# Output projection after attention moved from float32 to float32r operands, with new aliased views for the head outputs and the folded output weights

A Trainium2 kernel in raw Bass, reviewed for correctness before it was run.

## The reference

~~~python
import numpy as np
import jax
import jax.numpy as jnp
def _softmax(x, axis=-1):
    return jax.nn.softmax(x, axis=axis)
def _gelu(x):
    return jax.nn.gelu(x, approximate=True)
def _silu(x):
    return jax.nn.silu(x)
def _sigmoid(x):
    return jax.nn.sigmoid(x)
def _layernorm(x, axis=-1, eps=1e-05):
    m = jnp.mean(x, axis=axis, keepdims=True)
    v = jnp.var(x, axis=axis, keepdims=True)
    return (x - m) / jnp.sqrt(v + eps)
def _scatter_add(tgt, idx, src, axis=0):
    return tgt.at[idx].add(src)
def _segment_sum(src, seg, n):
    return jax.ops.segment_sum(src, seg, n)
kernel_name = 'mk_adaln_d1_jaxref_r4_218331'
def setup_inputs(seed: int=0):
    np.random.seed(seed)
    _w = jnp.asarray
    def _L0_attn_setup():
        import jax, jax.numpy as jnp
        import numpy as np
        KEY_DIM = 16
        key = jax.random.key(seed)
        k1, k2, k3, k4, k5 = jax.random.split(key, 5)
        B, N, D, H, KD, VD = (2, 512, 256, 16, 16, 64)
        return {'x': jax.random.normal(k1, (B, N, D), dtype=jnp.float32), 'query_proj': jax.random.normal(k2, (H, KD, D), dtype=jnp.float32) * 0.02, 'key_proj': jax.random.normal(k3, (H, KD, D), dtype=jnp.float32) * 0.02, 'value_proj': jax.random.normal(k4, (H, VD, D), dtype=jnp.float32) * 0.02, 'output_proj': jax.random.normal(k5, (D, H, VD), dtype=jnp.float32) * 0.02}
    _L0_attn_in = _L0_attn_setup()
    def _L0_ffn_setup():
        import jax, jax.numpy as jnp
        import numpy as np
        BLOCK = 16
        _GRID = jnp.array([0.0, 0.5, 1.0, 1.5, 2.0, 3.0, 4.0, 6.0], dtype=jnp.float32)
        _MID = jnp.array([0.25, 0.75, 1.25, 1.75, 2.5, 3.5, 5.0], dtype=jnp.float32)
        def fp4_quant_dequant(x):
            shape = x.shape
            xb = x.reshape(shape[:-1] + (shape[-1] // BLOCK, BLOCK))
            scale = jnp.max(jnp.abs(xb), axis=-1, keepdims=True) / 6.0
            scale = jnp.maximum(scale, jnp.float32(1e-12))
            xn = xb / scale
            idx = jnp.searchsorted(_MID, jnp.abs(xn))
            q = _GRID[idx] * jnp.sign(xn) * scale
            return q.reshape(shape)
        def fp4_linear(x, w):
            xq = fp4_quant_dequant(x)
            wq = fp4_quant_dequant(w)
            return jnp.einsum('bsk,nk->bsn', xq, wq)
        key = jax.random.key(seed)
        k1, k2, k3, k4 = jax.random.split(key, 4)
        H, I = (256, 704)
        x = jax.random.normal(k1, (4, 1024, H), dtype=jnp.float32)
        w_gate = jax.random.normal(k2, (I, H), dtype=jnp.float32) * 0.02
        w_up = jax.random.normal(k3, (I, H), dtype=jnp.float32) * 0.02
        w_down = jax.random.normal(k4, (H, I), dtype=jnp.float32) * 0.02
        return {'x': x, 'w_gate': w_gate, 'w_up': w_up, 'w_down': w_down}
    _L0_ffn_in = _L0_ffn_setup()
    _L0_c = _w((lambda *s: np.random.randn(*s).astype(np.float32) * 0.05)(2, 256))
    _L0_wmod = _w((lambda *s: np.random.randn(*s).astype(np.float32) * 0.05)(256, 6 * 256) * 256 ** (-0.5))
    _d = {'L0_attn_x': _L0_attn_in['x'], 'L0_attn_query_proj': _L0_attn_in['query_proj'], 'L0_attn_key_proj': _L0_attn_in['key_proj'], 'L0_attn_value_proj': _L0_attn_in['value_proj'], 'L0_attn_output_proj': _L0_attn_in['output_proj'], 'L0_ffn_w_gate': _L0_ffn_in['w_gate'], 'L0_ffn_w_up': _L0_ffn_in['w_up'], 'L0_ffn_w_down': _L0_ffn_in['w_down'], 'L0_c': _L0_c, 'L0_wmod': _L0_wmod}
    _x0 = _d['L0_attn_x']
    _d['L0_attn_x'] = jax.random.normal(jax.random.fold_in(jax.random.key(seed), 1), (2, 2048, 256), dtype=_x0.dtype)
    del _x0
    return _d
def reference(L0_attn_x, L0_attn_query_proj, L0_attn_key_proj, L0_attn_value_proj, L0_attn_output_proj, L0_ffn_w_gate, L0_ffn_w_up, L0_ffn_w_down, L0_c, L0_wmod):
    def _L0_attn_ref(x, query_proj, key_proj, value_proj, output_proj):
        import jax, jax.numpy as jnp
        import numpy as np
        KEY_DIM = 16
        q = jnp.einsum('bnd,hkd->bnhk', x, query_proj)
        k = jnp.einsum('bnd,hkd->bnhk', x, key_proj)
        v = jnp.einsum('bnd,hvd->bnhv', x, value_proj)
        sim = jnp.einsum('bnkh,bmhk->bnhm', q, k)
        scale = jnp.asarray(1.0 / np.sqrt(KEY_DIM), dtype=sim.dtype)
        attn = jax.nn.softmax(sim * scale, axis=1)
        o = jnp.einsum('bnhm,bmhv->bnhv', attn, v)
        return jnp.einsum('bnhv,dhv->bnd', o, output_proj)
    def _L0_ffn_ref(x, w_gate, w_up, w_down):
        import jax, jax.numpy as jnp
        import numpy as np
        BLOCK = 16
        _GRID = jnp.array([0.0, 0.5, 1.0, 1.5, 2.0, 3.0, 4.0, 6.0], dtype=jnp.float32)
        _MID = jnp.array([0.25, 0.75, 1.25, 1.75, 2.5, 3.5, 5.0], dtype=jnp.float32)
        def fp4_quant_dequant(x):
            shape = x.shape
            xb = x.reshape(shape[:-1] + (shape[-1] // BLOCK, BLOCK))
            scale = jnp.max(jnp.abs(xb), axis=-1, keepdims=True) / 6.0
            scale = jnp.maximum(scale, jnp.float32(1e-12))
            xn = xb / scale
            idx = jnp.searchsorted(_MID, jnp.abs(xn))
            q = _GRID[idx] * jnp.sign(xn) * scale
            return q.reshape(shape)
        def fp4_linear(x, w):
            xq = fp4_quant_dequant(x)
            wq = fp4_quant_dequant(w)
            return jnp.einsum('bsk,nk->bsn', xq, wq)
        gate = fp4_linear(x, w_gate)
        y = fp4_linear(x, w_up)
        h = jax.nn.silu(gate) * y
        return fp4_linear(h, w_down)
    x = L0_attn_x
    mod = (_silu(L0_c) @ L0_wmod).reshape(L0_c.shape[0], 6, 1, -1)
    sa, ca, ga, sb, cb, gb = (mod[:, 0], mod[:, 1], mod[:, 2], mod[:, 3], mod[:, 4], mod[:, 5])
    ga = (2 * (ga >= 0) - 1) * jnp.maximum(jnp.abs(ga), 0.25)
    gb = (2 * (gb >= 0) - 1) * jnp.maximum(jnp.abs(gb), 0.25)
    h = _layernorm(x, axis=-1) * (1 + ca) + sa
    x = x + ga * _L0_attn_ref(h, L0_attn_query_proj, L0_attn_key_proj, L0_attn_value_proj, L0_attn_output_proj)
    h = _layernorm(x, axis=-1) * (1 + cb) + sb
    x = x + gb * _L0_ffn_ref(h, L0_ffn_w_gate, L0_ffn_w_up, L0_ffn_w_down)
    return x
_drawn_inputs = setup_inputs
def setup_inputs(seed=0):
    import zlib
    import numpy as np
    out = dict(_drawn_inputs(seed))
    spreads = {}
    factors = {'L0_attn_query_proj': 8.0,
     'L0_attn_key_proj': 8.0,
     'L0_attn_value_proj': 8.0,
     'L0_attn_output_proj': 8.0,
     'L0_ffn_w_gate': 7.731,
     'L0_ffn_w_up': 7.375,
     'L0_ffn_w_down': 7.314,
     'L0_c': 7.198,
     'L0_wmod': 7.369}
    for name, (base, spread) in spreads.items():
        noise = np.random.default_rng([zlib.crc32(name.encode()), seed]).standard_normal(out[name].shape)
        drawn = base * np.exp(spread * noise) if base else spread * noise
        out[name] = jnp.asarray(drawn.astype(out[name].dtype))
    for name, factor in factors.items():
        out[name] = (out[name] * factor).astype(out[name].dtype)
    return out
~~~

## The kernel before

This version passed the check below.

Parts that the change does not touch are left out, as marked.

~~~python
import concourse.bass as bass
from concourse import mybir
from contextlib import ExitStack
F32 = mybir.dt.float32
F16 = mybir.dt.float16
BF16 = mybir.dt.bfloat16
I32 = mybir.dt.int32
F32R = mybir.dt.float32r
ALU = mybir.AluOpType
ACT = mybir.ActivationFunctionType
AX = mybir.AxisListType
B, N, D, H, VD, F = 2, 2048, 256, 16, 64, 704
HV = H * VD
P = 128
NT = N // P
EPS = 1e-5
BELOW_ONE = 1.0 - 2.0 ** -24
SNAP = 1.5 * 2.0 ** 22
EXPONENT = 0x7F800000
SQUARE = (2.0 ** 23 / 12.0) ** 0.5
FLOOR = 5461.0 * 1024.0
LEAST = 1e-30
GROUP = 4
NG = NT // GROUP
JT = H * NT
JG = JT // GROUP
UNITS = 2 * JT
LAG = 7
ERING = 8
EARLY = 9
FCH = 6
TILES = B * NT
QUADS = TILES // GROUP
V_AT, E_AT = 98272, 163808
WV_AT, WO_AT, OST_AT, VP_AT, WGU_AT, WQ_AT, WK_AT = 90080, 81888, 73696, 67552, 56288, 54240, 52192
# ... lines 36 to 63 left out
def adaln_block(nc, x, cT, wmod, wq, wk, wv, wo, wgu, wd, out):
    ctx = ExitStack()
    with ctx:
        def sb(name, shape, dt=F32):
            return ctx.enter_context(nc.sbuf_tensor(name, shape, dt))
        def place(name, shape, at, dt=F32):
            return nc.alloc_sbuf_tensor_at(name, shape, dt, offset=at)
        def tally(name, step=1):
            return Tally(ctx.enter_context(nc.semaphore(name)), step)
        def own(name):
            return Own(ctx.enter_context(nc.semaphore(name)))
        pe, act, dve, pool, sp = nc.tensor, nc.scalar, nc.vector, nc.gpsimd, nc.sync
        qk_d = nc.dram_tensor("qk_parts", [B, 2, 2, 256, N], F16).ap()
        o_d = nc.dram_tensor("o_heads", [B, HV, N], F32).ap()
        rows_d = nc.dram_tensor("mod_rows", [4, B, D], F32).ap()
        v_sb = place("v_sb", [P, NT * HV], V_AT)
        e_sb = place("e_sb", [P, ERING * N], E_AT)
        stq = sb("stq", [P, 2, N // 2], F16)
        stk = sb("stk", [P, 2, N], F16)
        wq_hi = sb("wq_hi", [P, 2, 256], F32R)
        wk_hi = sb("wk_hi", [P, 2, 256], F32R)
        wq_s = place("wq_s", [P, 2, 256], WQ_AT)
        wk_s = place("wk_s", [P, 2, 256], WK_AT)
        wv_s = place("wv_s", [P, 2, HV], WV_AT)
        wo_s = place("wo_s", [P, 8, D], WO_AT)
        wguT = place("wguT", [P, 2, 2 * F], WGU_AT)
        wdT = sb("wdT", [P, FCH, D])
        ga = sb("ga", [P, B, D])
        gb = sb("gb", [P, B, D])
        sbr = sb("sbr", [P, B, D])
# ... lines 94 to 99 left out
        ident = sb("ident", [P, P])
        ost = place("ost", [P, 2, 1024], OST_AT)
        vp = place("vp", [P, 3, GROUP, 2, VD], VP_AT)
        nm = sb("nm", [P, 4, GROUP, 2])
        ssum = sb("ssum", [P, 4, GROUP, 2])
# ... lines 105 to 111 left out
        st6 = sb("st6", [P, NG, GROUP, 6])
        mv = sb("mv", [P, NG, GROUP, 2])
        ve = sb("ve", [P, NG, GROUP])
        rstd = sb("rstd", [P, NG, GROUP])
        mhalf = sb("mhalf", [P, GROUP])
        quarter4 = sb("quarter4", [P, 2, B])
        sc4 = sb("sc4", [P, 4, 2, B])
        qs = sb("qs", [P, 3, 88])
        constants = sb("constants", [P, 2])
        epsilon, zero = constants[:, 0:1], constants[:, 1:2]
        shifts = sb("shifts", [P, 4])
        nmean, shift = shifts[:, 0:2], shifts[:, 2:4]
        slot = [ctx.enter_context(nc.psum_tensor(f"slot{i}", [P, 1024], F32)) for i in range(3)]
        acc = ctx.enter_context(nc.psum_tensor("acc", [P, 1024], F32))
        quarter = [slot[2][:, 0:512], slot[2][:, 512:1024], acc[:, 0:512], acc[:, 512:1024]]
        def region(tensor, at, *shape):
            size = 1
            for s in shape:
                size *= s
            v = tensor[:, at:at + size]
            if len(shape) == 2:
                return v.rearrange("p (a b) -> p a b", b=shape[1])
            if len(shape) == 3:
                return v.rearrange("p (a b c) -> p a b c", b=shape[1], c=shape[2])
            return v
        def blocks(ap):
            return ap.rearrange("p (a b) -> p a b", b=16)
        def wide(ap, nb):
            return ap.unsqueeze(2).to_broadcast([P, nb, 16])
        wgu_r = region(v_sb, 13568, 11, D)
        wd_r = [region(v_sb, 10752, F), region(v_sb, 10752 + F, F)]
        w_xn = ost[:, :, :].rearrange("p a b -> p (a b)")[:, 0:1408]
        w_big = vp[:, :, :, :, :].rearrange("p a b c d -> p (a b c d)")[:, 0:1408]
        wm = region(v_sb, 4480, 2, 1536)
        mrow = region(v_sb, 12288, 4, D)
        tmp = region(v_sb, 10240, 2, D)
        x_v = region(v_sb, 0, NT, D)
        hT_at = [4096, 6144, 12288, 14336]
        hT = [region(e_sb, at, 2, 512) for at in hT_at]
        hT_lo = [place(f"hT_lo{g}", [P, 2, 512], E_AT + at * 4, F32R) for g, at in enumerate(hT_at)]
        hT_hi = [place(f"hT_hi{g}", [P, 2, 512], E_AT + (at + 1024) * 4, F32R) for g, at in enumerate(hT_at)]
        wq_lo = place("wq_lo", [P, 2, 256], WQ_AT, F32R)
        wk_lo = place("wk_lo", [P, 2, 256], WK_AT, F32R)
        wv_hi = place("wv_hi", [P, 2, HV], WO_AT, F32R)
        wv_lo = place("wv_lo", [P, 2, HV], WV_AT, F32R)
        xn_r = region(e_sb, 0, NG, GROUP, D)
        part_r = [e_sb[:, at:at + 2048].bitcast(F16).rearrange("p (r a n) -> p r a n", r=4, a=2) for at in (8192, 10240)]
        wsq = [region(e_sb, 12288, 2, 256), region(e_sb, 12800, 2, 256)]
        x_t = x.rearrange("(b t p) d -> b p t d", p=P, t=NT)
        out_t = out.rearrange("(t p) d -> t p d", p=P)
        wm_d = wmod.rearrange("(k p) n -> p k n", p=P)
        v_v = v_sb[:, :].rearrange("p (t n) -> p t n", n=HV)
        e_v = e_sb[:, :].rearrange("p (r n) -> p r n", n=N)
        o_r = region(v_sb, 0, 2, 8, 512)
        xi_r = region(v_sb, 8192, 2, GROUP, D)
        wob = [place("wob0", [P, 8, D], WV_AT), wo_s]
        wgu_hi = [place(f"wgu_hi{k}", [P, 2 * F], V_AT + (10240 + k * 1408) * 4, F32R) for k in range(2)]
        wgu_lo = place("wgu_lo", [P, 2, 2 * F], WGU_AT, F32R)
        wdb = [region(v_sb, 13056, FCH, D), region(e_sb, 10848, FCH, D)]
        wdb_lo = [place("wdb_lo0", [P, FCH, D], V_AT + 13056 * 4, F32R), place("wdb_lo1", [P, FCH, D], E_AT + 10848 * 4, F32R)]
        wdb_hi = [place("wdb_hi0", [P, FCH, D], VP_AT, F32R), place("wdb_hi1", [P, FCH, D], E_AT + 12384 * 4, F32R)]
        x2_r = region(e_sb, 0, 7, D)
        mix = region(e_sb, 1792, F + D)
        mix_n = region(e_sb, 2752, F + D)
        mix_sq = e_sb[:, 3712:4192].bitcast(BF16)
        mix_q = region(e_sb, 4192, 2, F + D)
        zx = region(e_sb, 6112, D)
        sg = region(e_sb, 7136, 2, F)
        outb = region(e_sb, 10080, 3, D)
        xqT_lo = place("xqT_lo", [P, 2, 2, P], E_AT + 6368 * 4, F32R)
        xqT_hi = place("xqT_hi", [P, 2, 2, P], WQ_AT, F32R)
        hqT_lo = place("hqT_lo", [P, 2, FCH, P], E_AT + 8544 * 4, F32R)
        hqT_hi = place("hqT_hi", [P, 2, FCH, P], OST_AT, F32R)
        gu = [slot[0], slot[1]]
        tp = slot[2]
        proj = [slot[i][:, 0:D] for i in range(3)] + [acc[:, 0:D]] * (TILES - 3)
        def mix_range(i):
            return 0 if 0 <= i - 3 < TILES else F, F + D if 0 <= i - 1 < TILES else F
        got_c, got_mod, got_mod2 = tally("got_c", 16), tally("got_mod", 16), tally("got_mod2", 16)
        got_qkw, got_wv, got_wo = tally("got_qkw", 32), tally("got_wv", 16), tally("got_wo", 16)
        got_gu, got_wd, rows_out, got_rows = tally("got_gu", 16), tally("got_wd", 32), tally("rows_out", 16), tally("got_rows", 64)
        got_x = [tally(f"got_x{g}", 16) for g in range(NG)]
        part_out = [[tally(f"part_out{p}_{r}", 16) for r in range(4)] for p in range(2)]
        stack_in = [tally(f"stack_in{s}", 128) for s in range(2)]
        o_out = [tally(f"o_out{s}", 32) for s in range(2)]
        o_in = [tally(f"o_in{s}", 32) for s in range(2)]
        out_out = [tally(f"out_out{s}", 16) for s in range(3)]
        made_ident, made_half, rstd_made, wv_low = tally("made_ident"), tally("made_half"), tally("rstd_made"), tally("wv_low")
        diff_made, vp_made = tally("diff_made"), tally("vp_made")
        wsq_made, root_made = tally("wsq_made"), tally("root_made")
        wo_folded, wd_folded, spread = tally("wo_folded"), tally("wd_folded"), tally("spread")
        input_made, in_scaled, hid_scaled = tally("input_made"), tally("in_scaled"), tally("hid_scaled")
        pool_own = own("pool_own")
        c_exp, wqk_high, wv_high, tok_out = tally("c_exp"), tally("wqk_high"), tally("wv_high"), tally("tok_out")
        part_high, v_act, gu_turned = tally("part_high"), tally("v_act"), tally("gu_turned")
        dn_turned, exped, cor_made, took_high = tally("dn_turned"), tally("exped"), tally("cor_made"), tally("took_high")
        wgu_high, wdb_high, xq_high, hq_high = tally("wgu_high"), tally("wdb_high"), tally("xq_high"), tally("hq_high")
        silu_made, mix_squared, zx_made = tally("silu_made"), tally("mix_squared"), tally("zx_made")
        c_silu, mod_cols, xn_made, var_made = tally("c_silu"), tally("mod_cols"), tally("xn_made"), tally("var_made")
        part_low, wqk_low, tok_low, v_dve = tally("part_low"), tally("wqk_low"), tally("tok_low"), tally("v_dve")
        most_made, ratio_made, even_made = tally("most_made"), tally("ratio_made"), tally("even_made")
        rows_read, rows_made, gu_quant, dn_quant = tally("rows_read"), tally("rows_made"), tally("gu_quant"), tally("dn_quant")
        maxed, took_low = tally("maxed"), tally("took_low")
        wgu_low, wdb_low, x2_made, moments = tally("wgu_low"), tally("wdb_low"), tally("x2_made"), tally("moments")
        var2_made, hid_mul, out_made = tally("var2_made"), tally("hid_mul"), tally("out_made")
        mix_normal, mix_added, mix_snapped = tally("mix_normal"), tally("mix_added"), tally("mix_snapped")
        xq_low, hq_low = tally("xq_low"), tally("hq_low")
        dve_own = own("dve_own")
        mod_mm, rows_mm, tok_turned, qk_mm = tally("mod_mm"), tally("rows_mm"), tally("tok_turned"), tally("qk_mm")
        v_mm, gu_turn, dn_turn, scored = tally("v_mm"), tally("gu_turn"), tally("dn_turn"), tally("scored")
        half_attended = tally("half_attended")
# ... lines 223 to 267 left out
        def load_head_tokens(q):
            b, r = divmod(q, NG)
            sp.dma_start(o_r[:, q % 2], o_d[b, :, r * 512:(r + 1) * 512].rearrange("(c p) n -> p c n", p=P)).then_inc(o_in[q % 2].sem, 16)
        def load_tokens(q):
            b, r = divmod(q, NG)
# ... lines 273 to 281 left out
        def sync_program():
# ... lines 283 to 289 left out
            for b in range(B):
# ... lines 291 to 310 left out
                for j in range(JT + LAG):
                    if j == NT and b == 0:
                        sp.wait_ge(*rows_out.past(0))
                        for v, t in enumerate((ga, sbr, cb1, gb)):
                            sp.dma_start(t[:, :, :], rows_d[v:v + 1].to_broadcast([P, B, D])).then_inc(got_rows.sem, 16)
                    if j == ERING and b == B - 1:
                        sp.wait_ge(*v_mm.past(2 * B * NT - 1))
                        sp.dma_start(wo_s[:, :, :], wo.rearrange("(k p) n -> p k n", p=P)).then_inc(got_wo.sem, 16)
                    if j == JT - 8 and b + 1 < B:
                        sp.wait_ge(*vp_made.past(b * JG + JG - 4))
# ... lines 321 to 346 left out
        def products(o, pairs):
            for n, (xl, xh, wl, wh) in enumerate(pairs):
                for m, (a, w) in enumerate(((xh, wh), (xh, wl), (xl, wh))):
                    mm = pe.matmul(o, a, w, start=(n == 0 and m == 0), stop=(n == len(pairs) - 1 and m == 2))
            return mm
        def turn_tokens(b, g):
            z = slot[g % 2]
# ... lines 354 to 362 left out
            for k in range(2):
                for i in range(GROUP):
                    mm = pe.transpose(z[:, k * 512 + i * P:k * 512 + (i + 1) * P],
                                      xn_r[:, g, i, k * P:(k + 1) * P], ident[:, :])
            mm.then_inc(tok_turned.sem)
        def take_quarter(b, kind, n):
            q, before = uses[b][kind, n]
# ... lines 370 to 378 left out
        def bounds():
            pe.wait_ge(*wsq_made.past(0))
            pe.wait_ge(*most_made.past(0))
            for o in range(2):
                for r in range(2):
                    at = 4 * o + 2 * r
                    for k in range(2):
                        mm = pe.matmul(slot[1][:, at:at + 2], wsq[o][:, k, r * P:(r + 1) * P], most[:, 0, k, :],
                                       start=(k == 0), stop=(k == 1))
            mm.then_inc(bound_mm.sem)
        def queries_keys(b, g, r):
            w_lo, w_hi = (wq_lo, wq_hi) if r < 2 else (wk_lo, wk_hi)
# ... lines 391 to 400 left out
        def mod_rows_pe():
            pe.wait_ge(*got_mod2.past(0))
            for n in range(2):
                o = take_quarter(0, "rows", n)
                for k in range(2):
                    mm = pe.matmul(o[0:B, :], sc4[:, 1, k, :], wm[:, k, 512 + n * 512:1024 + n * 512],
                                   start=(k == 0), stop=(k == 1))
                mm.then_inc(rows_mm.sem)
        def turn_gate_up():
            pe.wait_ge(*gu_quant.past(1))
            for n in range(6):
                k, lo = n // 3, n % 3 * 4
                o = take_quarter(0, "gu", n)
                for j in range(min(4, 11 - lo)):
                    mm = pe.transpose(o[:, j * P:(j + 1) * P], wgu_r[:, lo + j, k * P:(k + 1) * P], ident[:, :])
                mm.then_inc(gu_turn.sem)
        def turn_down():
            pe.wait_ge(*dn_quant.past(1))
            for n in range(4):
                dt, lo, m = n // 2, (0, 4)[n % 2], (4, 2)[n % 2]
                o = take_quarter(1, "dn", n)
                for j in range(m):
                    w = min(P, F - (lo + j) * P)
                    mm = pe.transpose(o[0:w, j * P:(j + 1) * P],
                                      wd_r[dt][:, (lo + j) * P:(lo + j) * P + w], ident[:, :])
                mm.then_inc(dn_turn.sem)
        def prepare_pe(b):
            if b == 0:
# ... lines 429 to 451 left out
        def scores(b, j, half):
# ... lines 453 to 457 left out
            if u >= 3:
                pe.wait_ge(*exped.past(b * UNITS + u - 3))
            elif s < 2:
                pe.wait_ge(*tok_out.past(b * NG + 2 + s))
            else:
                for q in range(2):
                    pe.wait_ge(*quarter_read(last_uses[b][q]))
            for c in range(2):
                for side in range(2):
                    mm = pe.matmul(slot[s][side * VD:(side + 1) * VD, c * 512:(c + 1) * 512],
                                   stk[c * 64:c * 64 + 64, h % 2, i * P + side * VD:i * P + (side + 1) * VD],
                                   stq[c * 64:c * 64 + 64, h % 2, half * 512:half * 512 + 512], start=True, stop=True)
            mm.then_inc(scored.sem)
        def attend(b, n):
            pair, step = divmod(n, 4)
            j = 2 * pair + step % 2
            last = step >= 2
            h, i = divmod(j, NT)
            g, gi = divmod(j, GROUP)
            if step == 0 and gi == 0:
                pe.wait_ge(*vp_made.past(b * JG + g))
            if step == 0 and i == 0 and h:
                pe.wait_ge(*took_low.past(b * H + h - 1))
                pe.wait_ge(*took_high.past(b * H + h - 1))
            elif step == 0 and i == 0:
                for q in range(2, 4):
                    pe.wait_ge(*quarter_read(last_uses[b][q]))
            if step == 2:
                pe.wait_ge(*half_attended.past(b * JT // 2 + pair))
            for side in range(2):
                c = (pair + last + side) % 2
                rows = slice(side * 64, side * 64 + 64)
                for half in range(2):
                    n0 = half * 1024 + c * 512
                    mm = pe.matmul(acc[half * VD:(half + 1) * VD, c * 512:(c + 1) * 512], vp[rows, g % 3, gi, half, :],
                                   e_v[rows, j % ERING, n0:n0 + 512], start=(i == 0 and not last),
                                   stop=(i == NT - 1 and last))
            if step == 1:
                mm.then_inc(half_attended.sem)
            if last:
                mm.then_inc(attended.sem)
        def project(i):
            q, r = divmod(i, GROUP)
            b = i // NT
            if r == 0:
                pe.wait_ge(*o_in[q % 2].past(q // 2))
            if i == 0:
                pe.wait_ge(*wo_folded.past(15))
            if i < 3:
                pe.wait_ge(*exped.past(B * UNITS - 1))
            elif i == 3:
                pe.wait_ge(*took_low.past(B * H - 1))
            else:
                pe.wait_ge(*x2_made.past(i - 1))
            for c in range(8):
                mm = pe.matmul(proj[i], o_r[:, q % 2, c, r * P:(r + 1) * P], wob[b][:, c, :],
                               start=(c == 0), stop=(c == 7))
            mm.then_inc(proj_mm.sem)
        def turn_x(i):
            pe.wait_ge(*in_scaled.past(i))
            if i:
                pe.wait_ge(*xq_low.past(i - 1))
            else:
                pe.wait_ge(*took_high.past(B * H - 1))
            for k in range(2):
                mm = pe.transpose(acc[:, 768 + k * P:768 + (k + 1) * P],
                                  mix_q[:, (i + 1) % 2, F + k * P:F + (k + 1) * P], ident[:, :])
            mm.then_inc(x_turned.sem)
        def down(i):
            b = i // NT
            pe.wait_ge(*hq_low.past(i))
            if i % NT == 0:
                pe.wait_ge(*wdb_low.past(b))
            if i:
                pe.wait_ge(*out_made.past(i - 1))
            products(acc[:, 512:512 + D], [(hqT_lo[:, i % 2, c, :], hqT_hi[:, i % 2, c, :], wdb_lo[b][:, c, :],
                                            wdb_hi[b][:, c, :]) for c in range(FCH)]).then_inc(down_mm.sem)
        def turn_h(i):
            pe.wait_ge(*hid_scaled.past(i))
            if i:
                pe.wait_ge(*hq_low.past(i - 1))
            else:
                pe.wait_ge(*x2_made.past(2))
            for c in range(FCH):
                mm = pe.transpose(tp[:, c * P:(c + 1) * P], mix_q[:, (i + 3) % 2, c * P:(c + 1) * P], ident[:, :])
            mm.then_inc(h_turned.sem)
        def gate_up(i):
            pe.wait_ge(*xq_low.past(i))
            if i:
                pe.wait_ge(*hid_mul.past(i - 1))
                pe.wait_ge(*silu_made.past(i - 1))
            else:
                pe.wait_ge(*wgu_low.past(1))
                pe.wait_ge(*x2_made.past(1))
            for w in range(2):
                for c in range(2):
                    n0 = w * F + c * 352
                    mm = products(gu[w][:, c * 512:c * 512 + 352],
                                  [(xqT_lo[:, i % 2, k, :], xqT_hi[:, i % 2, k, :], wgu_lo[:, k, n0:n0 + 352],
                                    wgu_hi[k][:, n0:n0 + 352]) for k in range(2)])
                mm.then_inc((up_mm if w else gate_mm).sem)
        def tensor_program():
            pe.wait_ge(*got_mod.past(0))
            pe.wait_ge(*c_silu.past(0))
            for j in range(4):
                for k in range(2):
                    mm = pe.matmul(slot[2][:, 2 * j:2 * j + 2], wm[:, k, j * P:(j + 1) * P], sc4[:, 1, k, :],
                                   start=(k == 0), stop=(k == 1))
            mm.then_inc(mod_mm.sem)
            for b in range(B):
                prepare_pe(b)
# ... lines 569 to 782 left out
        def normalise(b, g):
# ... lines 784 to 786 left out
            for i in range(GROUP):
                ins = dve.tensor_scalar(xn_r[:, g, i, :], x_v[:, g * GROUP + i, :], mv[:, g, i, 0:1],
                                        rstd[:, g, i:i + 1], ALU.subtract, ALU.mult)
            ins.then_inc(xn_made.sem)
        def low_tokens(b, g):
            dve.wait_ge(*tok_out.past(b * NG + g))
            low(dve, hT_lo[g][:, :, :], hT[g], hT_hi[g][:, :, :]).then_inc(tok_low.sem)
        def weight_step(b, n):
# ... lines 795 to 807 left out
            elif s == 1:
                ins = dve.tensor_scalar(scale, amax, 1.0 / 6.0, 1e-12, ALU.mult, ALU.max)
            elif s == 2:
                ins = dve.reciprocal(inv, scale)
            elif s == 3:
                ins = dve.scalar_tensor_tensor(blocks(xn), blocks(src), BELOW_ONE, wide(inv, nb), ALU.mult, ALU.mult)
            elif s == 4:
                ins = dve.tensor_scalar(big.bitcast(I32), xn.bitcast(I32), EXPONENT, None, ALU.bitwise_and)
            elif s == 5:
                ins = dve.tensor_scalar(big, big, 1.0, SNAP, ALU.max, ALU.mult)
            elif s == 6:
                ins = dve.tensor_tensor(xn, xn, big, ALU.add)
            elif s == 7:
                ins = dve.tensor_tensor(xn, xn, big, ALU.subtract)
            else:
                dve.tensor_tensor(blocks(src), blocks(xn), wide(scale, nb), ALU.mult).then_inc((dn_quant if b else gu_quant).sem)
                return
            settle(ins)
        def mod_rows_dve():
            for n in range(2):
# ... lines 828 to 835 left out
                sign, size = tmp[0:B, 0, :], tmp[0:B, 1, :]
                settle(dve.tensor_scalar(sign, src, 0.0, 2.0, ALU.is_ge, ALU.mult))
                dve.scalar_tensor_tensor(size, sign, -1.0, src, ALU.add, ALU.mult).then_inc(rows_read.sem)
                dve.wait_ge(*rows_read.past(n))
                settle(dve.tensor_scalar(size, size, 0.25, None, ALU.max))
                dve.scalar_tensor_tensor(gate, sign, -1.0, size, ALU.add, ALU.mult).then_inc(rows_made.sem)
                dve.wait_ge(*rows_made.past(n))
        def level():
# ... lines 844 to 846 left out
            settle(dve.reciprocal(even[:, 1], bound[:, 1]))
            dve.tensor_tensor(bound[:, 0], bound[:, 0], even[:, 1], ALU.mult).then_inc(ratio_made.sem)
            dve.wait_ge(*root_made.past(0))
            settle(dve.tensor_scalar(bound[:, 0].bitcast(I32), bound[:, 1].bitcast(I32), EXPONENT, None, ALU.bitwise_and))
            dve.reciprocal(even[:, 1], bound[:, 0])
            dve.tensor_scalar(even[:, 0], bound[:, 0], 0.25, None, ALU.mult).then_inc(even_made.sem)
            dve.wait_ge(*even_made.past(0))
        def part_dve(b, g, r):
            n = (b * NG + g) * 4 + r
            dve.wait_ge(*part_high.past(n))
            dve.scalar_tensor_tensor(part_r[g % 2][:, r, 1, :], quarter_of(b, "qk", n), even[:, r // 2, r % 2, b:b + 1],
                                     part_r[g % 2][:, r, 0, :], ALU.mult, ALU.subtract).then_inc(part_low.sem)
        def take_values_dve(b, i):
            tile = b * NT + i
# ... lines 861 to 942 left out
        def token_moments(i):
# ... lines 944 to 946 left out
            if r == 0:
                dve.wait_ge(*o_in[q % 2].past(q // 2))
            dve.tensor_tensor(x2, xi_r[:, q % 2, r, :], proj[i], ALU.add).then_inc(x2_made.sem)
            dve.wait_ge(*x2_made.past(i))
            dve.bn_stats(st6[:, 0, 0, :], x2).then_inc(moments.sem)
# ... lines 952 to 955 left out
        def hidden_product(i):
            dve.wait_ge(*up_mm.past(i))
            dve.wait_ge(*silu_made.past(i))
            dve.tensor_tensor(mix[:, 0:F].rearrange("p (a b) -> p a b", b=352),
                              sg[:, i % 2, :].rearrange("p (a b) -> p a b", b=352),
                              gu[1][:, :].rearrange("p (a b) -> p a b", b=512)[:, :, 0:352], ALU.mult).then_inc(hid_mul.sem)
        def mix_normalise(i):
            lo, hi = mix_range(i)
# ... lines 964 to 972 left out
            if i >= 4:
                dve.wait_ge(*hid_scaled.past(i - 4))
            settle(dve.tensor_scalar(scale, amax, 1.0 / 6.0, 1e-12, ALU.mult, ALU.max))
            settle(dve.reciprocal(inv, scale))
            dve.scalar_tensor_tensor(blocks(mix_n[:, lo:hi]), blocks(mix[:, lo:hi]), BELOW_ONE, wide(inv, b1 - b0),
                                     ALU.mult, ALU.mult).then_inc(mix_normal.sem)
        def mix_snap(i):
            lo, hi = mix_range(i)
# ... lines 981 to 996 left out
            if i >= 3:
                dve.wait_ge(*out_out[i % 3].past(i // 3 - 1))
            dve.tensor_tensor(outb[:, i % 3, :], x2_r[:, i % 7, :], acc[:, 512:512 + D], ALU.add).then_inc(out_made.sem)
        def split_down_dve(b):
            dve.wait_ge(*wdb_high.past(b))
            low(dve, wdb_lo[b][:, :, :], wdb[b][:, :, :], wdb_hi[b][:, :, :]).then_inc(wdb_low.sem)
        def vector_program():
            dve.wait_ge(*got_c.past(0))
            dve.wait_ge(*c_exp.past(0))
            settle(dve.tensor_scalar(sc4[:, 2], sc4[:, 1], 1.0, None, ALU.add))
            settle(dve.reciprocal(sc4[:, 3], sc4[:, 2]))
            dve.tensor_tensor(sc4[:, 1], sc4[:, 0], sc4[:, 3], ALU.mult).then_inc(c_silu.sem)
            stats(0, 0)
            normalise(0, 0)
            stats(0, 1)
            dve.wait_ge(*mod_mm.past(0))
            dve.tensor_copy(sa[:, :, :], slot[2][:, 0:4].rearrange("p (k b) -> p k b", b=B))
            dve.tensor_scalar(a1[:, :, :], slot[2][:, 4:8].rearrange("p (k b) -> p k b", b=B),
                              1.0, None, ALU.add).then_inc(mod_cols.sem)
            dve.wait_ge(*mod_cols.past(0))
            dve.scalar_tensor_tensor(most[:, 0], a1[:, :, :], float(D), a1[:, :, :], ALU.mult, ALU.mult)
            settle(dve.tensor_tensor(most[:, 1], sa[:, :, :], sa[:, :, :], ALU.mult))
            dve.tensor_tensor(most[:, 0], most[:, 0], most[:, 1], ALU.add).then_inc(most_made.sem)
            for b in range(B):
                prepare_dve(b)
                attend_dve(b)
            token_moments(2)
            for i in range(2, TILES + 5):
                if 3 <= i < TILES + 3:
                    hidden_product(i - 3)
                if i <= TILES + 2:
                    mix_normalise(i)
                if i <= TILES + 1:
                    low_x(i - 2)
                if 4 <= i < TILES + 4:
                    low_h(i - 4)
                if i >= 5:
                    finish(i - 5)
                if i + 1 < TILES:
                    token_moments(i + 1)
                if i <= TILES + 2:
                    mix_snap(i)
                if i == 3:
                    split_down_dve(0)
                if i == NT:
                    split_down_dve(1)
        def inverse_root(b, g):
            pool.wait_ge(*var_made.past(b * NG + g))
            if b == 0 and g == 0:
                pool.wait_ge(*made_half.past(0))
            pool.tensor_tensor(rstd[:, g, :], ve[:, g, :], mhalf[:, :], ALU.pow).then_inc(rstd_made.sem)
        def fold_wo(b, c):
            if b == 0 and c == 0:
                pool.wait_ge(*got_wo.past(0))
                pool.wait_ge(*got_rows.past(0))
            pool.tensor_tensor(wob[b][:, c, :], wo_s[:, c, :], ga[:, b, :], ALU.mult).then_inc(wo_folded.sem)
        def fold_wd(b, c):
            if b == 0 and c == 0:
                pool.wait_ge(*dn_turned.past(5))
            pool.tensor_tensor(wdb[b][:, c, :], wdT[:, c, :], gb[:, b, :], ALU.mult).then_inc(wd_folded.sem)
        def prepare_pool(b):
            if b == 0:
                inverse_root(0, 1)
                pool.wait_ge(*ratio_made.past(0))
                pool.tensor_tensor(bound[:, 1], bound[:, 0], quarter4[:, :, :], ALU.pow).then_inc(root_made.sem)
                for g in range(2, NG):
                    inverse_root(b, g)
                pool.wait_ge(*wv_high.past(0))
                for k in range(2):
                    for c in range(0, HV, 256):
                        ins = low(pool, wv_lo[:, k, c:c + 256], wv_s[:, k, c:c + 256], wv_hi[:, k, c:c + 256])
                ins.then_inc(wv_low.sem)
        def attend_pool(b):
            for j in range(JT + LAG):
                g = j // GROUP - 1
                s = g % 4
                if j % GROUP == 0 and GROUP <= j <= JT:
                    pool.wait_ge(*cor_made.past(b * JG + g))
                    sem, n = pool_own.next()
                    pool.tensor_tensor(wsum[:, s], cor[:, s], ssum[:, s], ALU.mult).then_inc(sem)
                    pool.wait_ge(sem, n)
                    sem, n = pool_own.next()
                    pool.tensor_tensor(tot[:, s, :], wsum[:, s, :, 0], wsum[:, s, :, 1], ALU.add).then_inc(sem)
                    pool.wait_ge(sem, n)
                    sem, n = pool_own.next()
                    pool.tensor_tensor(rtot[:, s, :], tot[:, s, :], mone[:, :], ALU.pow).then_inc(sem)
                    pool.wait_ge(sem, n)
                    h, i0 = divmod(GROUP * g, NT)
                    sem, n = pool_own.next()
                    pool.tensor_tensor(fac[:, s], cor[:, s], rtot[:, s, :].unsqueeze(2).to_broadcast([P, GROUP, 2]),
                                       ALU.mult).then_inc(sem)
                    pool.wait_ge(sem, n)
                    if g >= 3:
                        pool.wait_ge(*attended.past(b * JT + GROUP * (g - 3) + GROUP - 1))
                    if h == 0:
                        pool.wait_ge(*v_act.past(b * NT + i0 + GROUP - 1))
                        pool.wait_ge(*v_dve.past(b * NT + i0 + GROUP - 1))
                    if g == 0:
                        pool.wait_ge(*(dn_quant if b else gu_quant).past(1))
                    pool.tensor_tensor(
                        vp[:, g % 3],
                        v_v[:, i0:i0 + GROUP, h * VD:(h + 1) * VD].unsqueeze(2).to_broadcast([P, GROUP, 2, VD]),
                        fac[:, s].unsqueeze(3).to_broadcast([P, GROUP, 2, VD]), ALU.mult).then_inc(vp_made.sem)
                if j % GROUP == GROUP - 1 and j < JT:
                    g, s = j // GROUP, j // GROUP % 4
                    pool.wait_ge(*maxed.past(b * UNITS + 2 * j + 1))
                    if g >= 4:
                        pool.wait_ge(*cor_made.past(b * JG + g - 4))
                    pool.tensor_tensor(dlt[:, s, :, 0], nm[:, s, :, 1], nm[:, s, :, 0], ALU.subtract)
                    sem, n = pool_own.next()
                    pool.tensor_tensor(dlt[:, s, :, 1], nm[:, s, :, 0], nm[:, s, :, 1], ALU.subtract).then_inc(sem)
# ... lines 1108 to 1120 left out
        def inverse_root2(i):
# ... lines 1122 to 1131 left out
            pool.wait_ge(sem, n)
            pool.tensor_tensor(shift[:, t], nmean[:, t], rstd[:, i % 2, 0:1], ALU.mult).then_inc(rstd2_made.sem)
        def spread_input(i):
            pool.wait_ge(*zx_made.past(i))
            pool.tensor_tensor(zx, zx, cb1[:, i // NT, :], ALU.mult).then_inc(spread.sem)
            pool.wait_ge(*spread.past(i))
            if i:
                pool.wait_ge(*mix_normal.past(i - 1))
            pool.tensor_tensor(mix[:, F:F + D], zx, sbr[:, i // NT, :], ALU.add).then_inc(input_made.sem)
        def scale_mix(i):
# ... lines 1142 to 1145 left out
            if hi > F:
                if i >= 3:
                    pool.wait_ge(*x_turned.past(i - 3))
                pool.tensor_tensor(blocks(mix_q[:, i % 2, F:hi]), blocks(mix_n[:, F:hi]), wide(qs[:, 1, 44:60], 16),
                                   ALU.mult).then_inc(in_scaled.sem)
            if lo == 0:
                pool.tensor_tensor(blocks(mix_q[:, i % 2, 0:F]), blocks(mix_n[:, 0:F]), wide(qs[:, 1, 0:44], 44),
                                   ALU.mult).then_inc(hid_scaled.sem)
        def gpsimd_program():
            pool.memset(ident[:, :], 0.0).then_inc(made_ident.sem)
# ... lines 1156 to 1165 left out
            pool.wait_ge(*got_qkw.past(0))
            pool.tensor_tensor(wsq[0], wq_s[:, :, :], wq_s[:, :, :], ALU.mult)
            pool.tensor_tensor(wsq[1], wk_s[:, :, :], wk_s[:, :, :], ALU.mult).then_inc(wsq_made.sem)
            for b in range(B):
                prepare_pool(b)
# ... lines 1171 to 1188 left out
_OUT = (B * N, D)
def kernel(**inputs):
# ... lines 1191 to 1208 left out
    for name, v in laid.items():
        v = _np.ascontiguousarray(v)
        arrays[f"in_{name}"] = v
        args.append(nc.dram_tensor(f"in_{name}", v.shape, _mybir.dt.from_np(v.dtype), kind="ExternalInput").ap())
    args.append(nc.dram_tensor("out_0", _OUT, _mybir.dt.float32, kind="ExternalOutput").ap())
# ... lines 1214 to 1217 left out
~~~

## The change

The output projection multiplies the attention heads by the gate-folded output weights in float32. The change runs those matmuls on float32r operands, so that each output tile needs one fast pass per contraction chunk. The head tokens are viewed through a float32r tensor placed over the buffer the DMA fills. The GpSimd fold now writes the weights directly as float32r, while the schedule, addresses and semaphores stay as they were.

~~~diff
--- before.py
+++ after.py
@@ -163,8 +163,10 @@
         v_v = v_sb[:, :].rearrange("p (t n) -> p t n", n=HV)
         e_v = e_sb[:, :].rearrange("p (r n) -> p r n", n=N)
         o_r = region(v_sb, 0, 2, 8, 512)
         xi_r = region(v_sb, 8192, 2, GROUP, D)
+        o_rr = place("o_rr", [P, 2, 8, 512], V_AT, F32R)
+        wob_r = [place("wob_r0", [P, 8, D], WV_AT, F32R), place("wob_r1", [P, 8, D], WO_AT, F32R)]
         wob = [place("wob0", [P, 8, D], WV_AT), wo_s]
         wgu_hi = [place(f"wgu_hi{k}", [P, 2 * F], V_AT + (10240 + k * 1408) * 4, F32R) for k in range(2)]
         wgu_lo = place("wgu_lo", [P, 2, 2 * F], WGU_AT, F32R)
         wdb = [region(v_sb, 13056, FCH, D), region(e_sb, 10848, FCH, D)]
@@ -509,9 +511,9 @@
                 pe.wait_ge(*took_low.past(B * H - 1))
             else:
                 pe.wait_ge(*x2_made.past(i - 1))
             for c in range(8):
-                mm = pe.matmul(proj[i], o_r[:, q % 2, c, r * P:(r + 1) * P], wob[b][:, c, :],
+                mm = pe.matmul(proj[i], o_rr[:, q % 2, c, r * P:(r + 1) * P], wob_r[b][:, c, :],
                                start=(c == 0), stop=(c == 7))
             mm.then_inc(proj_mm.sem)
         def turn_x(i):
             pe.wait_ge(*in_scaled.past(i))
@@ -1048,9 +1050,9 @@
         def fold_wo(b, c):
             if b == 0 and c == 0:
                 pool.wait_ge(*got_wo.past(0))
                 pool.wait_ge(*got_rows.past(0))
-            pool.tensor_tensor(wob[b][:, c, :], wo_s[:, c, :], ga[:, b, :], ALU.mult).then_inc(wo_folded.sem)
+            pool.tensor_tensor(wob_r[b][:, c, :], wo_s[:, c, :], ga[:, b, :], ALU.mult).then_inc(wo_folded.sem)
         def fold_wd(b, c):
             if b == 0 and c == 0:
                 pool.wait_ge(*dn_turned.past(5))
             pool.tensor_tensor(wdb[b][:, c, :], wdT[:, c, :], gb[:, b, :], ALU.mult).then_inc(wd_folded.sem)
~~~

## The check

The check is the build for the chip, then a run in the instruction-level simulator with its race detector on. The run must end, and the outputs must be finite and agree with the reference within bounds. The ways it can end:

A. it passes
B. a data race: two accesses to the same memory (SBUF, PSUM or DRAM) that nothing orders, a PSUM bank conflict among them
C. a semaphore race: a wait that different increments can meet, or an increment or clear that is not ordered with a wait and can change what the wait sees
D. deadlock or hang: instructions wait on each other for ever, whether the build finds the cycle, the simulator stops, or the run times out
E. NaN or inf turns up in an output or on the way
F. wrong values: finite, but they differ from the reference by more than the check allows
G. a read of memory that was never written or still holds another tile's data, or an access out of bounds
H. the build refuses the kernel: no space, an operand or instruction that the hardware rules do not allow, or a check of the builder such as low-precision accumulation
I. the chip stops the program with an error

## The review, before the run

**Addresses and bounds.** `o_rr` is `[P, 2, 8, 512]` at `V_AT`, which is 8192 words or 32768 bytes per partition. It lies inside `v_sb` (65536 bytes, 98272 to 163808) and matches `region(v_sb, 0, 2, 8, 512)` element for element. `wob_r[0]` at `WV_AT` takes 8192 bytes and ends at 98272, exactly where `v_sb` starts. `wob_r[1]` at `WO_AT` ends at 90080, and `wo_s` has the same address. No byte moves.

**Order of accesses.** The head loads still increment `o_in`, and PE still waits on `o_in[q % 2].past(q // 2)`. The folds still increment `wo_folded`, and PE waits on `wo_folded.past(15)`, which is 16 increments for two batches of eight chunks. The fold for batch 1 is elementwise in place over `wo_s`, as before. Both operands keep their bytes, so no new race or semaphore pairing arises. Only the matmul gets shorter, and every consumer waits on `proj_mm`.

**PSUM.** `proj[i]` is still 256 columns in one bank, with `start=(c == 0)` and `stop=(c == 7)`. The trn2 PSUM page says float32r matmuls force the column group. These outputs span all 128 partitions from partition 0, so nothing spills. `down` already issues the same shape, a 128-column stationary and 256 moving columns in float32r. Both operands become float32r together.

**Initialised memory.** No instruction writes through `o_rr`. The bytes come from `load_head_tokens`, which writes `o_r`. By address they are written, so NaN fill is not a danger.

**Build rules.** Every other float32r operand visible here is written by an engine through a float32r tensor, such as `hT_lo`, `wgu_lo` and `wdb_lo`. `o_rr` is filled by a float32 DMA through another handle, so its values are never rounded to float32r. The DMA page says a float32r destination always casts and that casts need GpSimd, so the sync queue could not have written it as float32r. A rule on producers could refuse this. A rule that follows handles would find no offending writer. The passing version already has float32 writes over the bytes of its float32r aliases, which makes a purely address-based rule unlikely. This stays a real risk.

**Numerics.** This is the least trusted place. The kernel treats float32r as a short format. `products` takes three products, `((xh, wh), (xh, wl), (xl, wh))`, for gate/up and down. The split is only worth its cost if one float32r holds about half a float32 mantissa. The new projection uses one product with no low parts:

- `fold_wo` rounds the weights on write and drops the residual.
- The heads are used unrounded or cut on read.

Assuming about 12 significant bits, the projection error is roughly 1e-4 of its size. The branch is not small, because `ga` has magnitude at least 0.25 and the projection weights are scaled by 8. The error in `x2` is therefore near 1e-4 of a row's spread, against a few 1e-6 before.

`x2` is normalised and then snapped to a 4-bit grid. In grid units a standard deviation is about 3.2, so the shift is about 3e-4. The density summed over the seven midpoints is about 1.3, giving roughly 3e-4 crossings per element. That is about 0.08 per 256-element row, or some 300 rows of 4096 with an input code flipped.

One flip moves gate and up by about 1.6%. That moves many of the 704 hidden codes, and the row's FFN output then changes by about 5%. With the FFN branch as large as the residual, the overall relative error is near 1.4%. The float32 projection gave a small fraction of that.

The exact constants are estimates and the bound is not shown. A loose aggregate bound would let it pass. Against that, the code keeps split or full-precision operands on every other path into the quantiser, and even in `down` after it, which points to little slack.

**Finiteness and hang.** Rounding makes no NaN or inf. No wait count changes.

Chances: A 0.33, B 0.01, C 0.01, D 0.01, E 0.01, F 0.41, G 0.02, H 0.19, I 0.01.

Forecast: F

## The result

The version read memory that it had not written, or went out of bounds.

~~~text
RuntimeError: Attempt to read data for sbuf tensor o_rr_70 (id: 61) accessed memory that's potentially conflicting with
  - v_sb_49 (line 70, 
~~~

## The repair

A later version passed the same check. Against the failing version:

~~~diff
--- before.py
+++ after.py
@@ -263,19 +263,19 @@
         def store_head(b, h):
             s = h % 2
             sp.wait_ge(*took_low.past(b * H + h))
             sp.wait_ge(*took_high.past(b * H + h))
             for half in range(2):
                 sp.dma_start(o_d[b, h * VD:(h + 1) * VD, half * 1024:(half + 1) * 1024],
                              ost[half * VD:(half + 1) * VD, s, :]).then_inc(o_out[s].sem, 16)
         def load_head_tokens(q):
             b, r = divmod(q, NG)
-            sp.dma_start(o_r[:, q % 2], o_d[b, :, r * 512:(r + 1) * 512].rearrange("(c p) n -> p c n", p=P)).then_inc(o_in[q % 2].sem, 16)
+            sp.dma_start(o_rr[:, q % 2].bitcast(F32), o_d[b, :, r * 512:(r + 1) * 512].rearrange("(c p) n -> p c n", p=P)).then_inc(o_in[q % 2].sem, 16)
         def load_tokens(q):
             b, r = divmod(q, NG)
             sp.dma_start(xi_r[:, q % 2], x_t[b][:, r * GROUP:(r + 1) * GROUP, :]).then_inc(o_in[q % 2].sem, 16)
         def load_heads(q):
             b = q // NG
             sp.wait_ge(*proj_mm.past(GROUP * q - GROUP - 1))
             sp.wait_ge(*x2_made.past(GROUP * q - GROUP - 1))
             for o in range(2):
                 sp.wait_ge(*o_out[o].past(b * (H // 2) + H // 2 - 1))
~~~

## Why

The fault is one buffer written under one tensor and read under another. The change adds `o_rr = place("o_rr", [P, 2, 8, 512], V_AT, F32R)`, a new tensor over the first 32768 bytes per partition of `v_sb`. In `project` it replaces `o_r[:, q % 2, c, r * P:(r + 1) * P]` with `o_rr[:, q % 2, c, r * P:(r + 1) * P]`. The producer is not changed: `load_head_tokens` still runs `sp.dma_start(o_r[:, q % 2], ...)`, and `o_r` is `region(v_sb, 0, 2, 8, 512)`, a slice of `v_sb`.

The order of events follows from the code:

1. The head DMA writes the bytes and records them as data of `v_sb`.
2. The increments of `o_in[q % 2]` let PE pass `pe.wait_ge(*o_in[q % 2].past(q // 2))`.
3. A matmul in `project` asks for the same bytes as data of `o_rr`.
4. The simulator tracks which tensor the contents belong to. Nothing was ever written through `o_rr`, and the bytes belong to `v_sb`, so it refuses the read.

The message fits this: a read "for sbuf tensor o_rr_70" touched memory "potentially conflicting with" `v_sb_49`. The matmul in `project` is the only reader of `o_rr` in the change, and `project(0)` with `c == 0` is its first use in loop order. Counting from `def adaln_block` as line 64, line 70 is `return nc.alloc_sbuf_tensor_at(...)` inside `place`. So the printed part of the message names where `v_sb` was created, not the write that filled it.

The aliases of the passing version whose writes and reads are both printed follow the opposite rule. For example, `low(dve, wdb_lo[b][:, :, :], wdb[b][:, :, :], wdb_hi[b][:, :, :])` reads the old contents through `wdb` and writes through `wdb_lo`. PE then reads `wdb_lo`. Each of these consumers reads through the tensor that last wrote the bytes.

The repair changes one line. The DMA now writes `o_rr[:, q % 2].bitcast(F32)`, so the bytes belong to `o_rr` when the matmul reads them. The `bitcast(F32)` matters separately. The Trainium skill's page "DMA: Bandwidth & Descriptors" says that a float32r destination always casts and that only DMAs issued from GpSimd may cast. This DMA is issued from the sync queue and its source `o_d` is F32. A destination of plain `o_rr` would probably be refused; that is not run.

The repair moves no byte and adds no wait. Address, shape, source and semaphore stay the same, so it corrects the ownership record rather than the data flow. The rest of the change is not at fault. `fold_wo` writes `wob_r[b]` and `project` reads `wob_r[b]`, one tensor for both. The repaired version keeps those lines, and the single float32r product, and it passes. So the numerics and the build rules were within the check.

The message is cut off inside the first entry, so further conflicting tensors may have been listed. The trip on which the read was refused is not shown, only inferred from code order.

## On a chip

Probably no harm; this is the checker objecting, and no run on a chip is shown. The Trainium skill's "SBUF — State Buffer" page describes an operand as a start address with steps and counts, with no tensor identity, and in the code `o_r` and `o_rr` name the same bytes. The matmul still waits on `o_in`, so it would read landed data.

## The review in hindsight

The review had the decisive fact in hand and drew the wrong conclusion: "No instruction writes through `o_rr`. The bytes come from `load_head_tokens`, which writes `o_r`. By address they are written, so NaN fill is not a danger." It assumed that the simulator judges a read by address alone. The simulator also refuses bytes that belong to another tensor, and the review did not test the change against that rule.

Under "Build rules" it noticed that the visible float32r operands are written through their own tensors and that `o_rr` is "filled by a float32 DMA through another handle". It used this only for a rounding rule of the builder. It then reasoned that the passing version's float32 writes over aliased bytes made an address-based rule unlikely. Tracing an alias such as `wdb_lo` from last writer to reader would have shown a read that goes through the tensor that wrote last. The read of `o_rr` does not.

The forecast rested on "Assuming about 12 significant bits" and a bound that was not shown. The repaired version keeps the same float32r product and passes, so that estimate did not decide the check. Its findings on addresses, ordering and counts hold.

## What to carry to other kernels

When a change reads a buffer through a new alias placed over an old tensor, find the last writer of those bytes and check that it writes through the same alias. Matching addresses and a correct semaphore wait do not satisfy a simulator that tracks which tensor owns the contents. If the writer is a DMA from the sync queue, the alias is float32r and the source is a float32 DRAM tensor of the kernel's own, as `o_d` is here, and not a kernel input, write through the alias bitcast to float32, as the repaired version did, and check the output values, since this adds no step that rounds the data to float32r.
